# Causal masking of the softmax attention scores moved from TensorE to VectorE

A Trainium2 kernel in raw Bass, reviewed for correctness before it was run.

## The reference

~~~python
import numpy as np
import jax
import jax.numpy as jnp
def _softmax(x, axis=-1):
    return jax.nn.softmax(x, axis=axis)
def _gelu(x):
    return jax.nn.gelu(x, approximate=True)
def _silu(x):
    return jax.nn.silu(x)
def _sigmoid(x):
    return jax.nn.sigmoid(x)
def _layernorm(x, axis=-1, eps=1e-05):
    m = jnp.mean(x, axis=axis, keepdims=True)
    v = jnp.var(x, axis=axis, keepdims=True)
    return (x - m) / jnp.sqrt(v + eps)
def _scatter_add(tgt, idx, src, axis=0):
    return tgt.at[idx].add(src)
def _segment_sum(src, seg, n):
    return jax.ops.segment_sum(src, seg, n)
kernel_name = 'mk_macaron_d2_jaxref_r8_f95d7f'
def setup_inputs(seed: int=0):
    np.random.seed(seed)
    _w = jnp.asarray
    def _L0_attn_setup():
        import jax, jax.numpy as jnp
        import numpy as np
        B, T, D, H, R = (4, 512, 128, 16, 32)
        DH = D // H
        key = jax.random.key(seed)
        ks = jax.random.split(key, 5)
        s = 0.02
        return {'x': jax.random.normal(ks[0], (B, T, D), dtype=jnp.float32), 'Wq': jax.random.normal(ks[1], (D, D), dtype=jnp.float32) * s, 'bq': jnp.zeros((D,), dtype=jnp.float32), 'Wd': jax.random.normal(ks[2], (D, R), dtype=jnp.float32) * s, 'bd': jnp.zeros((R,), dtype=jnp.float32), 'Wu': jax.random.normal(ks[3], (R, 2 * D), dtype=jnp.float32) * s, 'bu': jnp.zeros((2 * D,), dtype=jnp.float32), 'Wo': jax.random.normal(ks[4], (D, D), dtype=jnp.float32) * s, 'bo': jnp.zeros((D,), dtype=jnp.float32)}
    _L0_attn_in = _L0_attn_setup()
    def _L0_ffn_setup():
        import jax, jax.numpy as jnp
        import numpy as np
        D_MODEL = 128
        key = jax.random.key(seed)
        k_x, k_w, k_a1, k_a2 = jax.random.split(key, 4)
        x = jax.random.normal(k_x, (4, 256, D_MODEL), dtype=jnp.float32)
        weight = jax.random.normal(k_w, (D_MODEL, D_MODEL), dtype=jnp.float32) * 0.02
        aux_weight1 = jax.random.normal(k_a1, (D_MODEL, D_MODEL), dtype=jnp.float32) * 0.02
        aux_weight2 = jax.random.normal(k_a2, (D_MODEL, D_MODEL), dtype=jnp.float32) * 0.02
        bias = jnp.zeros((D_MODEL,), dtype=jnp.float32)
        return {'x': x, 'weight': weight, 'aux_weight1': aux_weight1, 'aux_weight2': aux_weight2, 'bias': bias}
    _L0_ffn_in = _L0_ffn_setup()
    def _L1_attn_setup():
        import math
        import jax, jax.numpy as jnp
        import numpy as np
        B, C, D = (4, 256, 128)
        DQ = DV = 64
        H = 16
        key = jax.random.key(seed)
        kx, kq, kk, kv, kw = jax.random.split(key, 5)
        x = jax.random.normal(kx, (B, C, D), dtype=jnp.float32)
        Q = jax.random.normal(kq, (DQ, D, H), dtype=jnp.float32) / math.sqrt(D)
        K = jax.random.normal(kk, (DQ, D, H), dtype=jnp.float32) / math.sqrt(D)
        V = jax.random.normal(kv, (DV, D, H), dtype=jnp.float32) / math.sqrt(D)
        W = jax.random.normal(kw, (D, DV, H), dtype=jnp.float32) / math.sqrt(DV)
        return {'x': x, 'Q': Q, 'K': K, 'V': V, 'W': W}
    _L1_attn_in = _L1_attn_setup()
    def _L1_ffn_setup():
        import jax, jax.numpy as jnp
        import numpy as np
        B, N, D = (4, 256, 128)
        SPARSITY = 0.01
        key = jax.random.key(seed)
        k1, k2, k3 = jax.random.split(key, 3)
        x = jax.random.normal(k1, (B, N, D), dtype=jnp.float32)
        spatial = jax.random.normal(k2, (D, D), dtype=jnp.float32) * 0.02
        freq = jnp.fft.fft(spatial, axis=-1)
        k = int(D * SPARSITY)
        mag = jnp.abs(freq)
        kth = jax.lax.top_k(mag, k)[0][:, -1:]
        w_sparse = jnp.where(mag >= kth, freq, 0.0 + 0j)
        bias = jax.random.normal(k3, (D,), dtype=jnp.float32) * 0.01
        return {'x': x, 'w_freq_real': jnp.real(w_sparse).astype(jnp.float32), 'w_freq_imag': jnp.imag(w_sparse).astype(jnp.float32), 'bias': bias}
    _L1_ffn_in = _L1_ffn_setup()
    _d = {'L0_attn_x': _L0_attn_in['x'], 'L0_attn_Wq': _L0_attn_in['Wq'], 'L0_attn_bq': _L0_attn_in['bq'], 'L0_attn_Wd': _L0_attn_in['Wd'], 'L0_attn_bd': _L0_attn_in['bd'], 'L0_attn_Wu': _L0_attn_in['Wu'], 'L0_attn_bu': _L0_attn_in['bu'], 'L0_attn_Wo': _L0_attn_in['Wo'], 'L0_attn_bo': _L0_attn_in['bo'], 'L0_ffn_weight': _L0_ffn_in['weight'], 'L0_ffn_aux_weight1': _L0_ffn_in['aux_weight1'], 'L0_ffn_aux_weight2': _L0_ffn_in['aux_weight2'], 'L0_ffn_bias': _L0_ffn_in['bias'], 'L1_attn_Q': _L1_attn_in['Q'], 'L1_attn_K': _L1_attn_in['K'], 'L1_attn_V': _L1_attn_in['V'], 'L1_attn_W': _L1_attn_in['W'], 'L1_ffn_w_freq_real': _L1_ffn_in['w_freq_real'], 'L1_ffn_w_freq_imag': _L1_ffn_in['w_freq_imag'], 'L1_ffn_bias': _L1_ffn_in['bias']}
    _x0 = _d['L0_attn_x']
    _d['L0_attn_x'] = jax.random.normal(jax.random.fold_in(jax.random.key(seed), 1), (32, 256, 128), dtype=_x0.dtype)
    del _x0
    return _d
def reference(L0_attn_x, L0_attn_Wq, L0_attn_bq, L0_attn_Wd, L0_attn_bd, L0_attn_Wu, L0_attn_bu, L0_attn_Wo, L0_attn_bo, L0_ffn_weight, L0_ffn_aux_weight1, L0_ffn_aux_weight2, L0_ffn_bias, L1_attn_Q, L1_attn_K, L1_attn_V, L1_attn_W, L1_ffn_w_freq_real, L1_ffn_w_freq_imag, L1_ffn_bias):
    def _L0_attn_ref(x, Wq, bq, Wd, bd, Wu, bu, Wo, bo):
        import jax, jax.numpy as jnp
        import numpy as np
        B, T, D, H, R = (4, 512, 128, 16, 32)
        DH = D // H
        b, t = (x.shape[0], x.shape[1])
        q = (x @ Wq + bq).reshape(b, t, H, DH)
        kv = ((x @ Wd + bd) @ Wu + bu).reshape(b, t, H, 2 * DH)
        k, v = (kv[..., :DH], kv[..., DH:])
        q = jax.nn.elu(q) + 1.0
        k = jax.nn.elu(k) + 1.0
        context = jnp.einsum('bthd,bthe->bhde', k, v)
        out = jnp.einsum('bthd,bhde->bthe', q, context)
        k_sum = k.sum(axis=1)
        z = 1.0 / (jnp.einsum('bthd,bhd->bth', q, k_sum) + 1e-06)
        out = out * z[..., None]
        return out.reshape(b, t, D) @ Wo + bo
    def _L0_ffn_ref(x, weight, aux_weight1, aux_weight2, bias):
        import jax, jax.numpy as jnp
        import numpy as np
        D_MODEL = 128
        h = jnp.einsum('btc,cd->btd', x, weight)
        h = jnp.einsum('btc,cd->btd', h, aux_weight1)
        h = jnp.einsum('btc,cd->btd', h, aux_weight2)
        return jnp.tanh(h + bias)
    def _L1_attn_ref(x, Q, K, V, W):
        import math
        import jax, jax.numpy as jnp
        import numpy as np
        B, C, D = (4, 256, 128)
        DQ = DV = 64
        H = 16
        d_query, d_embed, num_heads = Q.shape
        d_value = V.shape[0]
        sq = math.sqrt(d_query / d_embed)
        sv = math.sqrt(d_value / d_embed)
        q = jnp.einsum('qdh,bcd->bhcq', Q, x) * sq
        k = jnp.einsum('qdh,bcd->bhcq', K, x) * sq
        v = jnp.einsum('vdh,bcd->bhcv', V, x) * sv
        att = jnp.einsum('bhcq,bhCq->bhcC', q, k) / d_query
        T = x.shape[1]
        causal = jnp.arange(T)[:, None] >= jnp.arange(T)[None, :]
        att = jnp.where(causal, att, -jnp.inf)
        p = jax.nn.softmax(att, axis=-1)
        y = jnp.einsum('bhcC,bhCv->bhcv', p, v)
        z = jnp.einsum('dvh,bhcv->bcd', W, y) * (math.sqrt(d_embed / d_value) / num_heads)
        return z
    def _L1_ffn_ref(x, w_freq_real, w_freq_imag, bias):
        import jax, jax.numpy as jnp
        import numpy as np
        B, N, D = (4, 256, 128)
        SPARSITY = 0.01
        w = jax.lax.complex(w_freq_real, w_freq_imag)
        x_freq = jnp.fft.fft(x, axis=-1)
        y_freq = jnp.einsum('bnd,do->bno', x_freq, w)
        y = jnp.real(jnp.fft.ifft(y_freq, axis=-1))
        return y + bias
    x = L0_attn_x
    x = x + 0.5 * _L0_ffn_ref(_layernorm(x, axis=-1), L0_ffn_weight, L0_ffn_aux_weight1, L0_ffn_aux_weight2, L0_ffn_bias)
    x = x + _L0_attn_ref(_layernorm(x, axis=-1), L0_attn_Wq, L0_attn_bq, L0_attn_Wd, L0_attn_bd, L0_attn_Wu, L0_attn_bu, L0_attn_Wo, L0_attn_bo)
    x = x + 0.5 * _L0_ffn_ref(_layernorm(x, axis=-1), L0_ffn_weight, L0_ffn_aux_weight1, L0_ffn_aux_weight2, L0_ffn_bias)
    x = x + 0.5 * _L1_ffn_ref(_layernorm(x, axis=-1), L1_ffn_w_freq_real, L1_ffn_w_freq_imag, L1_ffn_bias)
    x = x + _L1_attn_ref(_layernorm(x, axis=-1), L1_attn_Q, L1_attn_K, L1_attn_V, L1_attn_W)
    x = x + 0.5 * _L1_ffn_ref(_layernorm(x, axis=-1), L1_ffn_w_freq_real, L1_ffn_w_freq_imag, L1_ffn_bias)
    return x
_drawn_inputs = setup_inputs
def setup_inputs(seed=0):
    import zlib
    import numpy as np
    out = dict(_drawn_inputs(seed))
    spreads = {'L0_attn_bq': (0.0, 2.0),
     'L0_attn_bd': (0.0, 0.8),
     'L0_attn_bu': (0.0, 0.306),
     'L0_attn_bo': (0.0, 0.1),
     'L0_ffn_bias': (0.0, 0.1)}
    factors = {'L0_attn_Wq': 25.951,
     'L0_attn_Wd': 8.0,
     'L0_attn_Wu': 8.0,
     'L0_ffn_weight': 4.997,
     'L0_ffn_aux_weight1': 4.945,
     'L0_ffn_aux_weight2': 5.054,
     'L1_attn_Q': 8.0,
     'L1_attn_K': 8.0,
     'L1_ffn_bias': 6.131}
    for name, (base, spread) in spreads.items():
        noise = np.random.default_rng([zlib.crc32(name.encode()), seed]).standard_normal(out[name].shape)
        drawn = base * np.exp(spread * noise) if base else spread * noise
        out[name] = jnp.asarray(drawn.astype(out[name].dtype))
    for name, factor in factors.items():
        out[name] = (out[name] * factor).astype(out[name].dtype)
    return out
~~~

## The kernel before

This version passed the check below.

Parts that the change does not touch are left out, as marked.

~~~python
import concourse.bass as bass
import numpy as np
from concourse import mybir
from contextlib import ExitStack
F32 = mybir.dt.float32
F32R = mybir.dt.float32r
BF16 = mybir.dt.bfloat16
ALU = mybir.AluOpType
ACT = mybir.ActivationFunctionType
AX = mybir.AxisListType
B, T, D = 32, 256, 128
P = 128
TILES = B * T // P
BT = T // P
G = 16
GT = TILES // G
GB = B // G
GW = GT * D
H0, R = 16, 32
E0 = D // H0
H, DQ, DV = 16, 64, 64
PAIRS = H // 2
EPS = 1e-5
Z_EPS = 1e-6
MASKED = -3.0e38
SCORE_SCALE = 1.0 / D
OUT_SCALE = 1.0 / H
LEAD = 3
class Count:
    def __init__(self, i, step=1, base=0):
        self.i, self.step, self.base = i, step, base
    def __add__(self, n):
        return Count(self.i, self.step, self.base + n)
    __radd__ = __add__
    def __sub__(self, n):
        return self + -n
    def __mul__(self, n):
        return Count(self.i, self.step * n, self.base * n)
    __rmul__ = __mul__
def count(n):
    return n.i * n.step + n.base if isinstance(n, Count) else n
def groups(eng, stages):
    def turn(t):
# ... lines 44 to 62 left out
    batch(B - 1, 1, last=True)
def above_0(n):
    return isinstance(n, Count) or n > 0
def build(nc, x, Wq, bq, Wd, bd, Wu, bu, Wo, bo, W1, W2, W3, ffn_bias, Q, K, V, W, w_re, w_im, fft_bias, dft, out):
    ctx = ExitStack()
    with ctx:
        def sb(name, shape, dt=F32):
            return ctx.enter_context(nc.sbuf_tensor(name, shape, dt))
        def sem(name):
            return ctx.enter_context(nc.semaphore(name))
        x_all = sb("x_all", [P, TILES * D])
        ident = sb("ident", [P, P])
        ident_bf = sb("ident_bf", [P, P], BF16)
        mask_bf = sb("mask_bf", [P, 2, P], BF16)
        ones_bf = sb("ones_bf", [P, 512], BF16)
        head_mask = sb("head_mask", [P, 4, P])
        wq_s = sb("wq_s", [P, D]); wd_s = sb("wd_s", [P, R]); wu_s = sb("wu_s", [R, 2 * D])
        bd_s = sb("bd_s", [R, 1]); wo_s = sb("wo_s", [P, D])
        w123_s = sb("w123_s", [P, 3, D]); wre_s = sb("wre_s", [P, D]); wim_s = sb("wim_s", [P, D])
        dft_s = sb("dft_s", [P, 3, D])
        rows = sb("rows", [1, 4 * D + 2 * D])
        BQ, BFFN, BFFT, BO, BU = 0, D, 2 * D, 3 * D, 4 * D
        space = sb("space", [P, 2 * BT * H * DV + 2 * PAIRS * T])
        q_raw, k_raw, v_raw = (space[0:DQ, k * D * H:(k + 1) * D * H] for k in range(3))
        w_raw = space[:, 3 * D * H:3 * D * H + DV * H]
        w_heads = space[:, 3 * D * H + DV * H:3 * D * H + 2 * DV * H]
# ... lines 89 to 92 left out
        bias_bf = sb("bias_bf", [P, 4, 512], BF16)
        biasq_bf = sb("biasq_bf", [P, P], BF16)
        FFN_B, FFT_B, BO_B, KV_B = range(4)
        kvrow = sb("kvrow", [1, 2 * D])
        rest = sb("rest", [1, 2, 512])
        bwide = sb("bwide", [1, 5, 512])
        g_hi = sb("g_hi", [P, H, D], F32R); g_lo = sb("g_lo", [P, H, D], F32R)
        v_hi = sb("v_hi", [P, H * DV], F32R); v_lo = sb("v_lo", [P, H * DV], F32R)
        wz = sb("wz", [P, PAIRS, D])
        half_neg = sb("half_neg", [P, GT]); eps_t = sb("eps_t", [P, GT])
        bst = sb("bst", [P, 2, GT, 6]); mv = sb("mv", [P, 2, GT, 2])
        veps = sb("veps", [P, 2, GT]); rstd = sb("rstd", [P, 2, GT])
        pause = sb("pause", [P, 1])
        xn = sb("xn", [P, 2, GW])
        xT = sb("xT", [P, 2, GW])
        th = sb("th", [P, 2, GW])
        eq = sb("eq", [P, GW]); ek = sb("ek", [P, GT, P])
        phq = sb("phq", [P, 2, GW]); phk = sb("phk", [P, GT, P])
        vones = sb("vones", [P, GT, 2 * P])
        cbd = sb("cbd", [P, GB, 2 * P])
        zr = sb("zr", [P, GW]); yT0 = sb("yT0", [P, GW])
        x_hi = sb("x_hi", [P, 2, T], F32R); x_lo = sb("x_lo", [P, 2, T], F32R)
        u_hi = sb("u_hi", [P, 2, 2, T], F32R); u_lo = sb("u_lo", [P, 2, 2, T], F32R)
        nmax = sb("nmax", [P, 2, 4]); rsum = sb("rsum", [P, 2, 4]); rinv = sb("rinv", [P, 2, 4])
        pr = sb("pr", [P, 2, 2, 3, P])
        pT = sb("pT", [P, 2, 2, 3, P])
        vv = space[:, 0:2 * BT * H * DV].rearrange("p (r t n) -> p r t n", r=2, t=BT)
        yT = space[:, 2 * BT * H * DV:].rearrange("p (r a t) -> p r a t", r=2, a=PAIRS)
        ps = ctx.enter_context(nc.psum_tensor("ps", [P, 8, 512], F32))
        in_first = sem("in_first"); in_rest = sem("in_rest")
        in_small = sem("in_small"); in_qk = sem("in_qk"); in_vw = sem("in_vw")
        pool_const = sem("pool_const"); dve_const = sem("dve_const")
        su_pe = sem("su_pe"); su_ev = sem("su_ev"); su_row = sem("su_row"); su_x = sem("su_x")
        su_hi = sem("su_hi"); su_lo = sem("su_lo"); w_heads_ready = sem("w_heads_ready")
        stats_done = sem("stats_done"); mv_ready = sem("mv_ready")
        pool_step = sem("pool_step"); rstd_ready = sem("rstd_ready")
        xn_ready = sem("xn_ready"); tr_done = sem("tr_done"); xT_ready = sem("xT_ready")
        mm_done = sem("mm_done"); th_ready = sem("th_ready"); x_ready = sem("x_ready")
        q_done = sem("q_done"); kv_done = sem("kv_done"); ek_ready = sem("ek_ready"); eq_ready = sem("eq_ready"); v0_ready = sem("v0_ready"); phi_ready = sem("phi_ready")
        ctx_done = sem("ctx_done"); cbd_ready = sem("cbd_ready"); nd_done = sem("nd_done")
        den_ready = sem("den_ready"); zr_ready = sem("zr_ready"); y0_ready = sem("y0_ready")
        u_done = sem("u_done"); uhi_ready = sem("uhi_ready"); ulo_ready = sem("ulo_ready")
        s_done = sem("s_done"); max_ready = sem("max_ready"); exp_ready = sem("exp_ready")
        rinv_ready = sem("rinv_ready"); pn_ready = sem("pn_ready"); pt_done = sem("pt_done")
        pTa_ready = sem("pTa_ready"); pTb_ready = sem("pTb_ready")
        pv_done = sem("pv_done"); y_ready = sem("y_ready")
        v_done = sem("v_done"); v_ready = sem("v_ready"); w_done = sem("w_done")
        xhi_ready = sem("xhi_ready"); xlo_ready = sem("xlo_ready")
        out_done = sem("out_done")
        block = ctx.enter_context(nc.Block())
        SMALL_LOADS = 16
# ... lines 144 to 147 left out
        LIN_Q, LIN_KV, LIN_C, LIN_N, LIN_D, LIN_O = 1, 2, 4, 5, 6, 7
        kv = ps[:, LIN_KV:LIN_KV + 2, :].rearrange("p b (t n) -> p (b t) n", n=2 * P)
        BANK_OUT = 2
        BANK_U, BANK_S, BANK_X, BANK_T = 0, 1, 5, 6
        y_bank = ps[:, BANK_T + 1, 512 - T:512]
        FFN1, LIN, FFN2, SPEC1, SPEC2 = range(5)
        X_BEFORE = {FFN1: 0, LIN: G, FFN2: 2 * G, SPEC1: 3 * G, SPEC2: 4 * G + B}
        X_SOFT = 4 * G
        LN_SOFT = 4 * G
        def ln_no(phase, g):
            return g + (phase * G if phase < SPEC2 else LN_SOFT + B)
        V_TURN = 4
        @block.sync
        def _(sp):
# ... lines 162 to 166 left out
            sp.dma_start(k_raw, K.rearrange("q d h -> q (d h)")).then_inc(in_qk, 16)
            sp.dma_start(v_raw, V.rearrange("q d h -> q (d h)")).then_inc(in_vw, 16)
            sp.dma_start(w_raw, W.rearrange("d v h -> d (v h)")).then_inc(in_vw, 16)
            with sp.Fori(0, G) as i:
                g = Count(i)
                sp.wait_ge(x_ready, count(g + (X_BEFORE[SPEC2] + 1)))
                sp.dma_start(out[bass.ds(count(g * GB), GB)].rearrange("b (t p) d -> p (b t) d", p=P),
                             xg(g).rearrange("p (t d) -> p t d", d=D)).then_inc(out_done, 16)
            sp.wait_ge(out_done, 16 * G)
        @block.gpsimd
        def _(pool):
            nc.gpsimd.memset(ident[:], 0.0).then_inc(pool_step, 1)
            nc.gpsimd.memset(mask_bf[:], 0.0).then_inc(pool_step, 1)
            nc.gpsimd.memset(head_mask[:], 1.0).then_inc(pool_step, 1)
            nc.gpsimd.memset(half_neg[:], -0.5)
            nc.gpsimd.memset(eps_t[:], EPS)
            nc.gpsimd.memset(ones_bf[:], 1.0)
            nc.gpsimd.memset(vones[:], 1.0)
            pool.wait_ge(pool_step, 3)
            nc.gpsimd.affine_select(out=ident[:], in_=ident[:], compare_op=ALU.not_equal, fill=1.0, base=0,
                                    pattern=[[-1, P]], channel_multiplier=1).then_inc(pool_const, 1)
            nc.gpsimd.affine_select(out=mask_bf[:], in_=mask_bf[:], compare_op=ALU.is_ge, fill=MASKED, base=0,
                                    pattern=[[0, 2], [-1, P]], channel_multiplier=1).then_inc(pool_const, 1)
            hm = head_mask[:].rearrange("p a (h e) -> p (a h) e", e=E0)
            nc.gpsimd.affine_select(out=hm, in_=hm, compare_op=ALU.is_ge, fill=0.0, base=0,
                                    pattern=[[0, 4], [-E0, H0], [0, E0]], channel_multiplier=1).then_inc(pool_step, 1)
            pool.wait_ge(pool_step, 4)
            nc.gpsimd.affine_select(out=hm, in_=hm, compare_op=ALU.is_ge, fill=0.0, base=E0 - 1,
                                    pattern=[[0, 4], [E0, H0], [0, E0]], channel_multiplier=-1).then_inc(pool_const, 1)
            POOL0 = 4
            pool.wait_ge(in_vw, 32)
            nc.gpsimd.tensor_copy(w_heads.rearrange("d (h v) -> d h v", h=H),
                                  w_raw.rearrange("d (v h) -> d h v", h=H)).then_inc(w_heads_ready, 1)
            def inv_std(n, j, w):
                pool.wait_ge(mv_ready, count(n + 1))
                if above_0(n - 1):
                    pool.wait_ge(xn_ready, count(n - 1))
                nc.gpsimd.tensor_tensor(veps[:, j, 0:w], mv[:, j, 0:w, 1], eps_t[:, 0:w], ALU.add).then_inc(pool_step, 1)
                pool.wait_ge(pool_step, count(n + (POOL0 + 1)))
                nc.gpsimd.tensor_tensor(rstd[:, j, 0:w], veps[:, j, 0:w], half_neg[:, 0:w], ALU.pow).then_inc(rstd_ready, 1)
            for phase in (FFN1, LIN, FFN2, SPEC1):
                groups(pool, [(2, lambda g, j: inv_std(ln_no(phase, g), j, GT))])
            def scale_probs(n, j):
                pool.wait_ge(rinv_ready, count(n + 1))
                r = rinv[:, j, :].rearrange("p (h q) -> p h q", h=2)
                nc.gpsimd.tensor_tensor(pr[:, j, :, 0, :], pr[:, j, :, 0, :],
                                        r[:, :, 0:1].to_broadcast([P, 2, P]), ALU.mult)
                nc.gpsimd.tensor_tensor(pr[:, j, :, 1:3, :].rearrange("p h b k -> p h (b k)"),
                                        pr[:, j, :, 1:3, :].rearrange("p h b k -> p h (b k)"),
                                        r[:, :, 1:2].to_broadcast([P, 2, 2 * P]), ALU.mult).then_inc(pn_ready, 1)
            inv_std(LN_SOFT, 0, BT)
            def batch(b, jb, first=False, last=False):
                for p in range(PAIRS):
                    scale_probs(b * PAIRS + p, p % 2)
                    if p == 1 and not last:
                        inv_std(b + (LN_SOFT + 1), 1 - jb, BT)
            batches(pool, batch)
            groups(pool, [(2, lambda g, j: inv_std(ln_no(SPEC2, g), j, GT))])
        @block.vector
        def _(dve):
            nc.vector.memset(bias_bf[:], 0.0)
            nc.vector.memset(biasq_bf[:], 0.0)
            nc.vector.memset(kvrow[:], 0.0).then_inc(dve_const, 1)
            dve.wait_ge(pool_const, 1)
            nc.vector.tensor_copy(ident_bf[:], ident[:]).then_inc(dve_const, 1)
            dve.wait_ge(in_small, 16 * SMALL_LOADS)
            row = [0]
            def rowstep(ins):
                row[0] += 1
                ins.then_inc(su_row, 1)
                dve.wait_ge(su_row, count(row[0]))
            def rep(dst, at, n, times):
                src = rows[0:1, at:at + n].unsqueeze(1).to_broadcast([1, times, n])
                return nc.vector.tensor_copy(dst.rearrange("p (a n) -> p a n", a=times), src)
            rowstep(rep(bwide[:, FFN_B, :], BFFN, D, 4))
            rowstep(rep(bwide[:, FFT_B, :], BFFT, D, 4))
            rowstep(nc.vector.tensor_scalar(bwide[:, FFT_B, :], bwide[:, FFT_B, :], 0.5, None, ALU.mult))
# ... lines 244 to 246 left out
            for s in range(2):
                rowstep(nc.vector.tensor_tensor(kvrow[:, s * D:(s + 1) * D].rearrange("p (h e) -> p h e", e=E0),
                                                ps[0:1, 4, s * D:(s + 1) * D].rearrange("p (h e) -> p h e", e=E0),
                                                bu_kv[:, s], ALU.add))
            rowstep(nc.vector.tensor_scalar(kvrow[:, 0:D], kvrow[:, 0:D], 1.0, None, ALU.add))
            rowstep(nc.vector.tensor_copy(bwide[:, KV_B, :].rearrange("p (a n) -> p a n", a=2),
                                          kvrow[:].unsqueeze(1).to_broadcast([1, 2, 2 * D])))
            rowstep(nc.vector.tensor_scalar(bwide[:, 4, 0:D], rows[:, BQ:BQ + D], 1.0, None, ALU.add))
            for i in range(5):
                n = 512 if i < 4 else D
                dst = bias_bf[:, i, :] if i < 4 else biasq_bf[:]
                cur = bwide[:, i, 0:n]
                for part in range(3):
                    piece = dst[32 * part:32 * part + 1, 0:n]
                    rowstep(nc.vector.tensor_copy(piece, cur))
                    if part < 2:
# ... lines 263 to 265 left out
                        cur = nxt
            nc.vector.memset(kvrow[:, 0:1], 0.0).then_inc(su_x, 1)
            def big_lo():
                for i in range(4):
# ... lines 270 to 274 left out
                for i in range(2):
                    dve.wait_ge(su_hi, count(4 + i + 1))
                    nc.vector.tensor_tensor(v_lo[:, 512 * i:512 * i + 512], ps[:, 4 + i, :],
                                            v_hi[:, 512 * i:512 * i + 512].bitcast(F32), ALU.subtract).then_inc(su_lo, 1)
            big_lo()
            def stats(n, xs, w, j, x_at):
                if above_0(x_at):
                    dve.wait_ge(x_ready, count(x_at))
                for t in range(w):
                    last = nc.vector.bn_stats(bst[:, j, t, :], xs(t))
                last.then_inc(stats_done, 1)
                dve.wait_ge(stats_done, count(n + 1))
                nc.vector.memset(pause[:], 0.0)
                for t in range(w):
                    last = nc.vector.bn_aggr(mv[:, j, t, :], bst[:, j, t, :])
                last.then_inc(mv_ready, 1)
            def normalise(n, xs, w, j):
                dve.wait_ge(rstd_ready, count(n + 1))
                if above_0(n - 1):
                    dve.wait_ge(tr_done, count(n - 1))
                for t in range(w):
                    last = nc.vector.tensor_scalar(xn[:, j, t * D:(t + 1) * D], xs(t), mv[:, j, t, 0:1],
                                                   rstd[:, j, t:t + 1], ALU.subtract, ALU.mult)
                last.then_inc(xn_ready, 1)
            def g_stats(phase):
# ... lines 300 to 305 left out
            def add_tanh(k):
                def f(g, j):
                    dve.wait_ge(th_ready, count(g + (k * G + 1)))
                    nc.vector.scalar_tensor_tensor(out=xg(g), in0=th[:, j, :], scalar=0.5, in1=xg(g),
                                                   op0=ALU.mult, op1=ALU.add).then_inc(x_ready, 1)
                return f
            def add_bank(done, base, bank):
                def f(g, j):
                    dve.wait_ge(done, count(g + (base + 1)))
                    nc.vector.tensor_tensor(xg(g), ps[:, bank(j), :], xg(g), ALU.add).then_inc(x_ready, 1)
                return f
            groups(dve, [(3, g_stats(FFN1)), (2, g_norm(FFN1)), (0, add_tanh(0))])
            def phi_k(g, j):
# ... lines 319 to 321 left out
                nc.vector.scalar_tensor_tensor(out=phk[:], in0=ek[:], scalar=1.0, in1=kv[:, :, 0:P],
                                               op0=ALU.min, op1=ALU.max).then_inc(phi_ready, 1)
            def phi_q(g, j):
                dve.wait_ge(eq_ready, count(g + 1))
                if above_0(g - 1):
                    dve.wait_ge(nd_done, count(g - 1))
                nc.vector.scalar_tensor_tensor(out=phq[:, j, :], in0=eq[:], scalar=1.0, in1=ps[:, LIN_Q, :],
                                               op0=ALU.min, op1=ALU.max).then_inc(phi_ready, 1)
            def context_mask(g, j):
                dve.wait_ge(ctx_done, count(g + 1))
# ... lines 332 to 346 left out
                stats(b + LN_SOFT, lambda t: xb(b, t, 1), BT, j, 4 * G)
            def ln_soft_norm(b, j):
                normalise(b + LN_SOFT, lambda t: xb(b, t, 1), BT, j)
            def x_low(b, j):
                dve.wait_ge(xhi_ready, count(b + 1))
                nc.vector.tensor_tensor(x_lo[:, j, :], ps[:, BANK_X, 0:T], x_hi[:, j, :].bitcast(F32), ALU.subtract).then_inc(xlo_ready, 1)
            def u_low(n, j):
                dve.wait_ge(uhi_ready, count(n + 1))
                if above_0(2 * n - 2):
                    dve.wait_ge(s_done, count(2 * n - 2))
                nc.vector.tensor_tensor(u_lo[:, j].rearrange("p h k -> p (h k)"), ps[:, BANK_U, :],
                                        u_hi[:, j].rearrange("p h k -> p (h k)").bitcast(F32), ALU.subtract).then_inc(ulo_ready, 1)
            def neg_max(n, j):
                out4 = nmax[:, j, :].rearrange("p (h q) -> p h q", h=2)
                dve.wait_ge(s_done, count(2 * n + 1))
                if above_0(2 * n - 2):
                    dve.wait_ge(exp_ready, count(2 * n - 2))
                nc.vector.tensor_reduce(out4[:, :, 0], ps[:, BANK_S + 2 * j, 0:2 * P].rearrange("p (h k) -> p h k", h=2),
                                        AX.X, ALU.max, negate=True).then_inc(max_ready, 1)
                dve.wait_ge(s_done, count(2 * n + 2))
                nc.vector.tensor_reduce(out4[:, :, 1], ps[:, BANK_S + 2 * j + 1, :].rearrange("p (h k) -> p h k", h=2),
                                        AX.X, ALU.max, negate=True).then_inc(max_ready, 1)
            def inv_sum(n, j):
                dve.wait_ge(exp_ready, count(2 * n + 2))
                if above_0(n - 1):
                    dve.wait_ge(pn_ready, count(n - 1))
                nc.vector.reciprocal(rinv[:, j, :], rsum[:, j, :]).then_inc(rinv_ready, 1)
            def probs_T(n, j):
                dve.wait_ge(pt_done, count(n + 1))
                if above_0(n - 1):
                    dve.wait_ge(pv_done, count(n - 1))
                nc.vector.tensor_copy(pT[:, j].rearrange("p h b q -> p (h b q)")[:, 0:512],
                                      ps[:, BANK_T, :]).then_inc(pTa_ready, 1)
            def add_z(b, j):
                dve.wait_ge(w_done, count(b + 1))
                nc.vector.tensor_tensor(xb(b), ps[:, BANK_X, 0:BT * D], xb(b), ALU.add).then_inc(x_ready, 1)
            ln_soft_stats(0, 0)
            ln_soft_norm(0, 0)
            x_low(0, 0)
            u_low(0, 0)
            u_low(1, 1)
            neg_max(0, 0)
            u_low(2, 0)
            neg_max(1, 1)
            def batch(b, jb, first=False, last=False):
                for p in range(PAIRS):
                    n, j = b * PAIRS + p, p % 2
                    inv_sum(n, j)
                    if not (first and p == 0):
                        probs_T(n - 1, 1 - j)
                    if not (last and p >= PAIRS - 3):
                        u_low(n + 3, 1 - j)
                    if not (last and p >= PAIRS - 2):
                        neg_max(n + 2, j)
                    if p == 0 and not last:
                        ln_soft_stats(b + 1, 1 - jb)
                    if p == 1 and not first:
                        add_z(b - 1, 1 - jb)
                    if p == 1 and not last:
                        ln_soft_norm(b + 1, 1 - jb)
                    if p == 2 and not last:
                        x_low(b + 1, 1 - jb)
            batches(dve, batch)
            probs_T(B * PAIRS - 1, 1)
            add_z(B - 1, 1)
            groups(dve, [(3, g_stats(SPEC2)), (2, g_norm(SPEC2)), (0, add_bank(mm_done, 4 * G, lambda j: BANK_OUT + j))])
        @block.scalar
        def _(act):
# ... lines 415 to 460 left out
            def exp_k(g, j):
                act.wait_ge(kv_done, count(g + 1))
                if above_0(2 * g - 1):
                    act.wait_ge(phi_ready, count(2 * g - 1))
                nc.scalar.activation(ek[:], kv[:, :, 0:P], ACT.Exp, bias=-1.0).then_inc(ek_ready, 1)
                if above_0(g):
                    act.wait_ge(ctx_done, count(g))
                nc.scalar.copy(vones[:, :, 0:P], kv[:, :, P:2 * P]).then_inc(v0_ready, 1)
            def exp_q(g, j):
                act.wait_ge(q_done, count(g + 1))
                if above_0(2 * g):
                    act.wait_ge(phi_ready, count(2 * g))
                nc.scalar.activation(eq[:], ps[:, LIN_Q, :], ACT.Exp, bias=-1.0).then_inc(eq_ready, 1)
            def denominator(g, j):
                act.wait_ge(nd_done, count(g + 1))
                if above_0(g):
                    act.wait_ge(y0_ready, count(g))
                nc.scalar.activation(zr[:], ps[:, LIN_D, :], ACT.Identity, bias=Z_EPS).then_inc(den_ready, 1)
            groups(act, [(1, xT_out(FFN1)), (0, tanh(FFN1, 0))])
            groups(act, [(1, exp_q), (1, exp_k), (0, denominator), (2, xT_out(LIN))])
            groups(act, [(1, xT_out(FFN2)), (0, tanh(FFN2, 1))])
            groups(act, [(1, xT_out(SPEC1))])
            def x_high(b, j):
                act.wait_ge(tr_done, count(b + (LN_SOFT + 1)))
                if above_0(2 * PAIRS * (b - 1)):
                    act.wait_ge(s_done, count(2 * PAIRS * (b - 1)))
                nc.scalar.copy(x_hi[:, j, :], ps[:, BANK_X, 0:T]).then_inc(xhi_ready, 1)
            def u_high(n, j):
                act.wait_ge(u_done, count(n + 1))
                if above_0(2 * n - 2):
                    act.wait_ge(s_done, count(2 * n - 2))
                nc.scalar.copy(u_hi[:, j].rearrange("p h k -> p (h k)"), ps[:, BANK_U, :]).then_inc(uhi_ready, 1)
            def exp_tile(n, j, qt):
                act.wait_ge(max_ready, count(2 * n + (1 + qt)))
                if qt == 0:
                    if above_0(n - 1):
                        act.wait_ge(pt_done, count(n - 1))
                    if above_0(n - 1):
                        act.wait_ge(rinv_ready, count(n - 1))
                w = (qt + 1) * P
                for h in range(2):
                    at = 2 * h + qt
                    dst = pr[:, j, h, 0, :] if qt == 0 else pr[:, j, h, 1:3, :].rearrange("p b k -> p (b k)")
                    last = nc.scalar.activation(dst, ps[:, BANK_S + 2 * j + qt, h * w:(h + 1) * w], ACT.Exp,
                                                bias=nmax[:, j, at:at + 1], accum_out=rsum[:, j, at:at + 1])
                last.then_inc(exp_ready, 1)
            def probs_T(n, j):
                act.wait_ge(pt_done, count(n + 1))
                if above_0(n - 1):
                    act.wait_ge(pv_done, count(n - 1))
                nc.scalar.copy(pT[:, j].rearrange("p h b q -> p (h b q)")[:, 512:768], ps[:, BANK_T + 1, 0:256]).then_inc(pTb_ready, 1)
            def values_out(b, j, c):
                act.wait_ge(v_done, count(4 * b + (c + 1)))
                if c == 0:
                    if above_0(PAIRS * (b - 1)):
                        act.wait_ge(pv_done, count(PAIRS * (b - 1)))
                nc.scalar.copy(vv[:, j, c % 2, 512 * (c // 2):512 * (c // 2) + 512], ps[:, BANK_X, :]).then_inc(v_ready, 1)
# ... lines 518 to 555 left out
        def _(pe):
            mm, tr = nc.tensor.matmul, nc.tensor.transpose
            wu_kv = wu_s[:].rearrange("r (h s e) -> r s h e", s=2, e=E0)
            pe.wait_ge(pool_const, 3)
            pe.wait_ge(in_small, 16 * SMALL_LOADS)
            tr(ps[:, 0, 0:D], w123_s[:, 0, :], ident[:])
            tr(ps[:, 0, D:2 * D], w123_s[:, 1, :], ident[:])
            tr(ps[0:R, 0, 2 * D:3 * D], wd_s[:], ident[:]).then_inc(su_pe, 1)
            cos, sin, nsin = (dft_s[:, k, :] for k in range(3))
            mm(ps[:, 1, 0:D], wre_s[:], cos, start=True, stop=False, skip_group_check=True)
            mm(ps[:, 1, 0:D], wim_s[:], sin, start=False, stop=True, skip_group_check=True)
            mm(ps[:, 2, 0:D], wim_s[:], cos, start=True, stop=False, skip_group_check=True)
            mm(ps[:, 2, 0:D], wre_s[:], nsin, start=False, stop=True, skip_group_check=True).then_inc(su_pe, 1)
            pe.wait_ge(su_ev, 1)
            mm(ps[:, 3, 0:D], wt_s[:, 1, :], w123_s[:, 2, :], start=True, stop=True)
# ... lines 571 to 576 left out
            mm(ps[:, 5, 0:D], wt_s[:, 0, :], w23[:], start=True, stop=True)
            mm(ps[:, 6, 0:D], abT[:, 0, :], cos, start=True, stop=False, skip_group_check=True)
            mm(ps[:, 6, 0:D], abT[:, 1, :], sin, start=False, stop=True, skip_group_check=True).then_inc(su_pe, 1)
            pe.wait_ge(in_qk, 32)
            q_h = q_raw.rearrange("q (d h) -> q h d", h=H)
# ... lines 582 to 602 left out
            def transpose(phase):
# ... lines 604 to 618 left out
                return f
            def product(phase, w, bias, freed, before):
                def f(g, j):
                    pe.wait_ge(xT_ready, count(g + (phase * G + 1)))
                    if above_0(g + (before - 1)):
                        pe.wait_ge(freed, count(g + (before - 1)))
                    bank = ps[:, BANK_OUT + j, :]
                    mm(bank, ones_bf[:, 0:P], bias_bf[:, bias, :], start=True, stop=False, skip_group_check=True)
                    for t in range(GT):
                        last = mm(bank[:, t * D:(t + 1) * D], xT[:, j, t * P:(t + 1) * P], w, start=False, stop=True,
                                  skip_group_check=True)
                    last.then_inc(mm_done, 1)
                return f
            groups(pe, [(1, transpose(FFN1)), (0, product(FFN1, wc[:], FFN_B, th_ready, 0))])
            def lin_project(g, j):
# ... lines 634 to 638 left out
                if above_0(g):
                    pe.wait_ge(v0_ready, count(g))
                mm(ps[:, LIN_Q, :], biasq_bf[:], ones_bf[:], start=True, stop=False, skip_group_check=True)
                mm(ps[:, LIN_Q, :], wq_s[:], xT[:, j, :], start=False, stop=True, skip_group_check=True).then_inc(q_done, 1)
                for k in range(2):
                    bank = ps[:, LIN_KV + k, :]
                    mm(bank, ones_bf[:, 0:P], bias_bf[:, KV_B, :], start=True, stop=False, skip_group_check=True)
                    for t in range(2):
                        last = mm(bank[:, t * 2 * D:(t + 1) * 2 * D], xT[:, j, (2 * k + t) * P:(2 * k + t + 1) * P],
                                  wkv[:], start=False, stop=True, skip_group_check=True)
                last.then_inc(kv_done, 1)
            def lin_context(g, j):
# ... lines 651 to 658 left out
            def lin_outputs(g, j):
                pe.wait_ge(cbd_ready, count(g + 1))
                pe.wait_ge(phi_ready, count(2 * g + 2))
                if above_0(g):
                    pe.wait_ge(y0_ready, count(g))
                for bank, at in ((LIN_D, P), (LIN_N, 0)):
                    for b in range(GB):
                        last = mm(ps[:, bank, b * T:(b + 1) * T], cbd[:, b, at:at + P], phq[:, j, b * T:(b + 1) * T],
                                  start=True, stop=True)
                last.then_inc(nd_done, 1)
            def lin_project_out(g, j):
                pe.wait_ge(y0_ready, count(g + 1))
                pe.wait_ge(x_ready, count(g + G))
                mm(ps[:, LIN_O, :], ones_bf[:, 0:P], bias_bf[:, BO_B, :], start=True, stop=False, skip_group_check=True)
                for t in range(GT):
                    last = mm(ps[:, LIN_O, t * D:(t + 1) * D], yT0[:, t * P:(t + 1) * P], wo_s[:], start=False, stop=True,
                              skip_group_check=True)
                last.then_inc(mm_done, 1)
            groups(pe, [(1, lin_project), (0, lin_outputs), (2, transpose(LIN)), (1, lin_context), (0, lin_project_out)])
            groups(pe, [(1, transpose(FFN2)), (0, product(FFN2, wc[:], FFN_B, th_ready, G))])
            groups(pe, [(1, transpose(SPEC1)), (0, product(SPEC1, circ[:], FFT_B, x_ready, 3 * G))])
            def x_transpose(b, j):
                pe.wait_ge(xn_ready, count(b + (LN_SOFT + 1)))
                for t in range(BT):
                    last = tr(ps[:, BANK_X, t * P:(t + 1) * P], xn[:, j, t * D:(t + 1) * D], ident[:])
                last.then_inc(tr_done, 1)
            def u_product(n, h2, jb, j):
                for k in range(2):
                    h = 2 * h2 + k
                    o = ps[:, BANK_U, k * T:(k + 1) * T]
                    mm(o, g_hi[:, h, :], x_hi[:, jb, :], start=True, stop=False, skip_group_check=True)
                    mm(o, g_hi[:, h, :], x_lo[:, jb, :], start=False, stop=False, skip_group_check=True)
                    last = mm(o, g_lo[:, h, :], x_hi[:, jb, :], start=False, stop=True, skip_group_check=True)
                last.then_inc(u_done, 1)
            def scores(n, jb, j):
                pe.wait_ge(ulo_ready, count(n + 1))
                if above_0(2 * n - 3):
                    pe.wait_ge(exp_ready, count(2 * n - 3))
                o = ps[:, BANK_S + 2 * j, 0:2 * P].rearrange("p (h k) -> p h k", h=2)
                uh, ul = (a[:, j, :, 0:P] for a in (u_hi, u_lo))
                xh, xl = x_hi[:, jb, 0:P], x_lo[:, jb, 0:P]
                mm(o, ident_bf[:], mask_bf[:], start=True, stop=False, skip_group_check=True)
                mm(o, xh, uh, start=False, stop=False, skip_group_check=True)
                mm(o, xh, ul, start=False, stop=False, skip_group_check=True)
                mm(o, xl, uh, start=False, stop=True, skip_group_check=True).then_inc(s_done, 1)
                if above_0(2 * n - 2):
                    pe.wait_ge(exp_ready, count(2 * n - 2))
                o = ps[:, BANK_S + 2 * j + 1, :].rearrange("p (h k) -> p h k", h=2)
                uh, ul = u_hi[:, j], u_lo[:, j]
                xh, xl = x_hi[:, jb, P:2 * P], x_lo[:, jb, P:2 * P]
                mm(o, xh, uh, start=True, stop=False, skip_group_check=True)
                mm(o[:, :, P:2 * P], ident_bf[:], mask_bf[:], start=False, stop=False, skip_group_check=True)
                mm(o, xh, ul, start=False, stop=False, skip_group_check=True)
                mm(o, xl, uh, start=False, stop=True, skip_group_check=True).then_inc(s_done, 1)
            def probs_transpose(n, j):
                pe.wait_ge(pn_ready, count(n + 1))
                if above_0(n):
                    pe.wait_ge(pTa_ready, count(n))
                for k in range(6):
                    if k == 4 and above_0(n):
                        pe.wait_ge(pTb_ready, count(n))
                        pe.wait_ge(y_ready, count(n))
                    last = tr(ps[:, BANK_T + k // 4, (k % 4) * P:(k % 4 + 1) * P], pr[:, j, k // 3, k % 3, :], ident[:])
                last.then_inc(pt_done, 1)
            def values(b, j, c):
                at = slice(512 * (c // 2), 512 * (c // 2) + 512)
                tok = slice((c % 2) * P, (c % 2 + 1) * P)
                mm(ps[:, BANK_X, :], x_hi[:, j, tok], v_hi[:, at], start=True, stop=False, skip_group_check=True)
                mm(ps[:, BANK_X, :], x_hi[:, j, tok], v_lo[:, at], start=False, stop=False, skip_group_check=True)
                mm(ps[:, BANK_X, :], x_lo[:, j, tok], v_hi[:, at], start=False, stop=True, skip_group_check=True).then_inc(v_done, 1)
            def products(n, p, jb, j):
                pe.wait_ge(pTa_ready, count(n + 1))
                pe.wait_ge(pTb_ready, count(n + 1))
                for kt in range(BT):
                    for k in range(2):
                        h = 2 * p + k
                        last = mm(y_bank[k * DV:(k + 1) * DV, kt * P:T], vv[:, jb, kt, h * DV:(h + 1) * DV],
                                  pT[:, j, k, 0:2, :] if kt == 0 else pT[:, j, k, 2, :], start=(kt == 0), stop=(kt == 1),
                                  skip_group_check=True)
                last.then_inc(pv_done, 1)
            def project_out(b, j):
# ... lines 740 to 793 left out
_INS = ["L0_attn_x", "L0_attn_Wq", "L0_attn_bq", "L0_attn_Wd", "L0_attn_bd", "L0_attn_Wu", "L0_attn_bu",
# ... lines 795 to 799 left out
def kernel(**inputs):
# ... lines 801 to 804 left out
    for name in _INS:
        a = np.ascontiguousarray(inputs[name])
        arrays[name] = a
        args.append(nc.dram_tensor(name, a.shape, mybir.dt.from_np(a.dtype), kind="ExternalInput").ap())
    arrays["dft"] = dft_tables()
    args.append(nc.dram_tensor("dft", (D, 3 * D), F32, kind="ExternalInput").ap())
    args.append(nc.dram_tensor("out", (B, T, D), F32, kind="ExternalOutput").ap())
# ... lines 812 to 815 left out
~~~

## The change

The scores of the second attention layer used to get their causal mask from an extra bf16 identity matmul into the PSUM group, followed by a negated max reduction on VectorE. This version drops those matmuls and the bf16 constants. VectorE now does one `tensor_tensor_reduce` per head and query tile: it adds an fp32 mask, negates the scores in place in PSUM, and takes the running minimum, which is the negated row maximum. ScalarE then evaluates `Exp` with `scale=-1.0` and that minimum as bias, so the softmax is unchanged while TensorE does less work.

~~~diff
--- before.py
+++ after.py
@@ -71,10 +71,9 @@
         def sem(name):
             return ctx.enter_context(nc.semaphore(name))
         x_all = sb("x_all", [P, TILES * D])
         ident = sb("ident", [P, P])
-        ident_bf = sb("ident_bf", [P, P], BF16)
-        mask_bf = sb("mask_bf", [P, 2, P], BF16)
+        mask = sb("mask", [P, T])
         ones_bf = sb("ones_bf", [P, 512], BF16)
         head_mask = sb("head_mask", [P, 4, P])
         wq_s = sb("wq_s", [P, D]); wd_s = sb("wd_s", [P, R]); wu_s = sb("wu_s", [R, 2 * D])
         bd_s = sb("bd_s", [R, 1]); wo_s = sb("wo_s", [P, D])
@@ -101,9 +100,9 @@
         wz = sb("wz", [P, PAIRS, D])
         half_neg = sb("half_neg", [P, GT]); eps_t = sb("eps_t", [P, GT])
         bst = sb("bst", [P, 2, GT, 6]); mv = sb("mv", [P, 2, GT, 2])
         veps = sb("veps", [P, 2, GT]); rstd = sb("rstd", [P, 2, GT])
-        pause = sb("pause", [P, 1])
+        pause = sb("pause", [P, 5])
         xn = sb("xn", [P, 2, GW])
         xT = sb("xT", [P, 2, GW])
         th = sb("th", [P, 2, GW])
         eq = sb("eq", [P, GW]); ek = sb("ek", [P, GT, P])
@@ -112,17 +111,17 @@
         cbd = sb("cbd", [P, GB, 2 * P])
         zr = sb("zr", [P, GW]); yT0 = sb("yT0", [P, GW])
         x_hi = sb("x_hi", [P, 2, T], F32R); x_lo = sb("x_lo", [P, 2, T], F32R)
         u_hi = sb("u_hi", [P, 2, 2, T], F32R); u_lo = sb("u_lo", [P, 2, 2, T], F32R)
-        nmax = sb("nmax", [P, 2, 4]); rsum = sb("rsum", [P, 2, 4]); rinv = sb("rinv", [P, 2, 4])
+        neg_max = sb("neg_max", [P, 2, 4]); rsum = sb("rsum", [P, 2, 4]); rinv = sb("rinv", [P, 2, 4])
         pr = sb("pr", [P, 2, 2, 3, P])
         pT = sb("pT", [P, 2, 2, 3, P])
         vv = space[:, 0:2 * BT * H * DV].rearrange("p (r t n) -> p r t n", r=2, t=BT)
         yT = space[:, 2 * BT * H * DV:].rearrange("p (r a t) -> p r a t", r=2, a=PAIRS)
         ps = ctx.enter_context(nc.psum_tensor("ps", [P, 8, 512], F32))
         in_first = sem("in_first"); in_rest = sem("in_rest")
         in_small = sem("in_small"); in_qk = sem("in_qk"); in_vw = sem("in_vw")
-        pool_const = sem("pool_const"); dve_const = sem("dve_const")
+        pool_const = sem("pool_const");
         su_pe = sem("su_pe"); su_ev = sem("su_ev"); su_row = sem("su_row"); su_x = sem("su_x")
         su_hi = sem("su_hi"); su_lo = sem("su_lo"); w_heads_ready = sem("w_heads_ready")
         stats_done = sem("stats_done"); mv_ready = sem("mv_ready")
         pool_step = sem("pool_step"); rstd_ready = sem("rstd_ready")
@@ -175,19 +174,19 @@
             sp.wait_ge(out_done, 16 * G)
         @block.gpsimd
         def _(pool):
             nc.gpsimd.memset(ident[:], 0.0).then_inc(pool_step, 1)
-            nc.gpsimd.memset(mask_bf[:], 0.0).then_inc(pool_step, 1)
+            nc.gpsimd.memset(mask[:], 0.0).then_inc(pool_step, 1)
             nc.gpsimd.memset(head_mask[:], 1.0).then_inc(pool_step, 1)
             nc.gpsimd.memset(half_neg[:], -0.5)
             nc.gpsimd.memset(eps_t[:], EPS)
             nc.gpsimd.memset(ones_bf[:], 1.0)
             nc.gpsimd.memset(vones[:], 1.0)
             pool.wait_ge(pool_step, 3)
             nc.gpsimd.affine_select(out=ident[:], in_=ident[:], compare_op=ALU.not_equal, fill=1.0, base=0,
                                     pattern=[[-1, P]], channel_multiplier=1).then_inc(pool_const, 1)
-            nc.gpsimd.affine_select(out=mask_bf[:], in_=mask_bf[:], compare_op=ALU.is_ge, fill=MASKED, base=0,
-                                    pattern=[[0, 2], [-1, P]], channel_multiplier=1).then_inc(pool_const, 1)
+            nc.gpsimd.affine_select(out=mask[:], in_=mask[:], compare_op=ALU.is_ge, fill=MASKED, base=P,
+                                    pattern=[[-1, T]], channel_multiplier=1).then_inc(pool_const, 1)
             hm = head_mask[:].rearrange("p a (h e) -> p (a h) e", e=E0)
             nc.gpsimd.affine_select(out=hm, in_=hm, compare_op=ALU.is_ge, fill=0.0, base=0,
                                     pattern=[[0, 4], [-E0, H0], [0, E0]], channel_multiplier=1).then_inc(pool_step, 1)
             pool.wait_ge(pool_step, 4)
@@ -225,11 +224,9 @@
         @block.vector
         def _(dve):
             nc.vector.memset(bias_bf[:], 0.0)
             nc.vector.memset(biasq_bf[:], 0.0)
-            nc.vector.memset(kvrow[:], 0.0).then_inc(dve_const, 1)
-            dve.wait_ge(pool_const, 1)
-            nc.vector.tensor_copy(ident_bf[:], ident[:]).then_inc(dve_const, 1)
+            nc.vector.memset(kvrow[:], 0.0)
             dve.wait_ge(in_small, 16 * SMALL_LOADS)
             row = [0]
             def rowstep(ins):
                 row[0] += 1
@@ -283,9 +280,9 @@
                 for t in range(w):
                     last = nc.vector.bn_stats(bst[:, j, t, :], xs(t))
                 last.then_inc(stats_done, 1)
                 dve.wait_ge(stats_done, count(n + 1))
-                nc.vector.memset(pause[:], 0.0)
+                nc.vector.memset(pause[:, 4:5], 0.0)
                 for t in range(w):
                     last = nc.vector.bn_aggr(mv[:, j, t, :], bst[:, j, t, :])
                 last.then_inc(mv_ready, 1)
             def normalise(n, xs, w, j):
@@ -355,18 +352,22 @@
                 if above_0(2 * n - 2):
                     dve.wait_ge(s_done, count(2 * n - 2))
                 nc.vector.tensor_tensor(u_lo[:, j].rearrange("p h k -> p (h k)"), ps[:, BANK_U, :],
                                         u_hi[:, j].rearrange("p h k -> p (h k)").bitcast(F32), ALU.subtract).then_inc(ulo_ready, 1)
-            def neg_max(n, j):
-                out4 = nmax[:, j, :].rearrange("p (h q) -> p h q", h=2)
+            def mask_scores(n, j):
                 dve.wait_ge(s_done, count(2 * n + 1))
                 if above_0(2 * n - 2):
                     dve.wait_ge(exp_ready, count(2 * n - 2))
-                nc.vector.tensor_reduce(out4[:, :, 0], ps[:, BANK_S + 2 * j, 0:2 * P].rearrange("p (h k) -> p h k", h=2),
-                                        AX.X, ALU.max, negate=True).then_inc(max_ready, 1)
-                dve.wait_ge(s_done, count(2 * n + 2))
-                nc.vector.tensor_reduce(out4[:, :, 1], ps[:, BANK_S + 2 * j + 1, :].rearrange("p (h k) -> p h k", h=2),
-                                        AX.X, ALU.max, negate=True).then_inc(max_ready, 1)
+                for qt in range(2):
+                    w = (qt + 1) * P
+                    if qt == 1:
+                        dve.wait_ge(s_done, count(2 * n + 2))
+                    nc.vector.memset(pause[:, 2 * j + qt:2 * j + qt + 1], 0.0)
+                    for h in range(2):
+                        o = ps[:, BANK_S + 2 * j + qt, h * w:(h + 1) * w]
+                        last = nc.vector.tensor_tensor_reduce(o, o, mask[:, T - w:T], -1.0, -MASKED, ALU.add, ALU.min,
+                                                              neg_max[:, j, 2 * h + qt:2 * h + qt + 1])
+                    last.then_inc(max_ready, 1)
             def inv_sum(n, j):
                 dve.wait_ge(exp_ready, count(2 * n + 2))
                 if above_0(n - 1):
                     dve.wait_ge(pn_ready, count(n - 1))
@@ -384,11 +385,11 @@
             ln_soft_norm(0, 0)
             x_low(0, 0)
             u_low(0, 0)
             u_low(1, 1)
-            neg_max(0, 0)
+            mask_scores(0, 0)
             u_low(2, 0)
-            neg_max(1, 1)
+            mask_scores(1, 1)
             def batch(b, jb, first=False, last=False):
                 for p in range(PAIRS):
                     n, j = b * PAIRS + p, p % 2
                     inv_sum(n, j)
@@ -396,9 +397,9 @@
                         probs_T(n - 1, 1 - j)
                     if not (last and p >= PAIRS - 3):
                         u_low(n + 3, 1 - j)
                     if not (last and p >= PAIRS - 2):
-                        neg_max(n + 2, j)
+                        mask_scores(n + 2, j)
                     if p == 0 and not last:
                         ln_soft_stats(b + 1, 1 - jb)
                     if p == 1 and not first:
                         add_z(b - 1, 1 - jb)
@@ -501,9 +502,9 @@
                 for h in range(2):
                     at = 2 * h + qt
                     dst = pr[:, j, h, 0, :] if qt == 0 else pr[:, j, h, 1:3, :].rearrange("p b k -> p (b k)")
                     last = nc.scalar.activation(dst, ps[:, BANK_S + 2 * j + qt, h * w:(h + 1) * w], ACT.Exp,
-                                                bias=nmax[:, j, at:at + 1], accum_out=rsum[:, j, at:at + 1])
+                                                bias=neg_max[:, j, at:at + 1], scale=-1.0, accum_out=rsum[:, j, at:at + 1])
                 last.then_inc(exp_ready, 1)
             def probs_T(n, j):
                 act.wait_ge(pt_done, count(n + 1))
                 if above_0(n - 1):
@@ -696,19 +697,17 @@
                     pe.wait_ge(exp_ready, count(2 * n - 3))
                 o = ps[:, BANK_S + 2 * j, 0:2 * P].rearrange("p (h k) -> p h k", h=2)
                 uh, ul = (a[:, j, :, 0:P] for a in (u_hi, u_lo))
                 xh, xl = x_hi[:, jb, 0:P], x_lo[:, jb, 0:P]
-                mm(o, ident_bf[:], mask_bf[:], start=True, stop=False, skip_group_check=True)
-                mm(o, xh, uh, start=False, stop=False, skip_group_check=True)
+                mm(o, xh, uh, start=True, stop=False, skip_group_check=True)
                 mm(o, xh, ul, start=False, stop=False, skip_group_check=True)
                 mm(o, xl, uh, start=False, stop=True, skip_group_check=True).then_inc(s_done, 1)
                 if above_0(2 * n - 2):
                     pe.wait_ge(exp_ready, count(2 * n - 2))
                 o = ps[:, BANK_S + 2 * j + 1, :].rearrange("p (h k) -> p h k", h=2)
                 uh, ul = u_hi[:, j], u_lo[:, j]
                 xh, xl = x_hi[:, jb, P:2 * P], x_lo[:, jb, P:2 * P]
                 mm(o, xh, uh, start=True, stop=False, skip_group_check=True)
-                mm(o[:, :, P:2 * P], ident_bf[:], mask_bf[:], start=False, stop=False, skip_group_check=True)
                 mm(o, xh, ul, start=False, stop=False, skip_group_check=True)
                 mm(o, xl, uh, start=False, stop=True, skip_group_check=True).then_inc(s_done, 1)
             def probs_transpose(n, j):
                 pe.wait_ge(pn_ready, count(n + 1))
~~~

## The check

The check is the build for the chip, then a run in the instruction-level simulator with its race detector on. The run must end, and the outputs must be finite and agree with the reference within bounds. The ways it can end:

A. it passes
B. a data race: two accesses to the same memory (SBUF, PSUM or DRAM) that nothing orders, a PSUM bank conflict among them
C. a semaphore race: a wait that different increments can meet, or an increment or clear that is not ordered with a wait and can change what the wait sees
D. deadlock or hang: instructions wait on each other for ever, whether the build finds the cycle, the simulator stops, or the run times out
E. NaN or inf turns up in an output or on the way
F. wrong values: finite, but they differ from the reference by more than the check allows
G. a read of memory that was never written or still holds another tile's data, or an access out of bounds
H. the build refuses the kernel: no space, an operand or instruction that the hardware rules do not allow, or a check of the builder such as low-precision accumulation
I. the chip stops the program with an error

## The review, before the run

**Mask contents.** `affine_select` keeps an element where `P + p - k >= 0`, over `[P, T]`.
- For `qt=1`, `w=256` and the slice is `mask[:, 0:256]`, so keys `k <= 128 + p` stay. That is correct for query `128 + p`.
- For `qt=0` the slice is `mask[:, 128:256]`. With `k = 128 + k'` the test becomes `p - k' >= 0`, which is also correct.

**Arithmetic.** Read as `out = (in0 op0 in1) * scale`, reduced by `op1` from `scalar`, the bank holds `-(s + m)`.
- The minimum starts at 3.0e38 and gives `-max(s + m)`. Every row has at least one allowed key, so the start value never wins.
- `Exp(-1.0 * o + neg_max)` equals `exp(s + m - max)`.
- Masked entries are about 3.0e38 in the bank, below the fp32 maximum of 3.4e38. Their exponent is about -3e38 and gives 0.

**Score banks 1 to 4.** PE writes, DVE rewrites in place, ACT reads.
- PE to DVE: `s_done` reaches `2n+1`, then `2n+2`, and DVE waits for each before touching that bank.
- DVE to ACT: `last.then_inc(max_ready, 1)` follows the `h=1` instruction, so there are two increments per `n`. `exp_tile` waits for `2n+1+qt`.
- Back to PE at `n+2`: PE waits for `exp_ready` at `2n+1` for the first bank and `2n+2` for the second. ACT has read by then, and DVE's in-place write came before that read.
- While ACT reads `qt=0`, DVE works on `qt=1` in a different bank, so there is no collision.

**PSUM accumulation.** Removing the mask matmul makes `mm(o, xh, uh, start=True, ...)` first in the `qt=0` group. It covers the same 256 columns. The `qt=1` group already opened that way.

**`neg_max` reuse.** DVE at `n` first waits for `exp_ready` at `2n-2`, so both exponentials of `n-2` have read this ring slot. The four columns `2h+qt` are distinct.

**`pause`.** Column `2j+qt` is rewritten only at `n+2`. That write lies behind the chain `max_ready`, ACT, `exp_ready`. Column 4 belongs to `stats` alone, as the whole tile did before.

**Mask visibility on DVE.** The direct `dve.wait_ge(pool_const, 1)` is gone.
- PE still waits for `pool_const` 3, which includes the mask's increment. DVE consumes PE results from setup onward, and `head_mask` already depends on this path.
- `rstd_ready` from the Pool queue comes later still.

**Removed `dve_const`.** Every visible use is gone. The `kvrow` memset is followed by several `rowstep` instructions with waits on `su_row` before `kvrow` is written again. The `bias_bf` memset already relied on such later completions. A wait on `dve_const` in an omitted line would be a name error. The sequence of `rowstep`, `su_pe` and `su_x` leaves little reason for one.

**Names.** The three calls become `mask_scores`, and the function does not share its name with the tensor `neg_max`. The visible `nmax` uses are replaced.

**Operands.** The instruction has one PSUM input, one SBUF input and an fp32 PSUM output. The Trainium skill's PSUM page allows VectorE at most one tensor input from PSUM and requires 4-byte writes, and both hold. `in0`, `in1` and `out` are all `[P, w]`, and the accumulator is `[P, 1]`.

**Space.** `mask` takes 1024 bytes per partition against 768 for the two bf16 constants, and `pause` grows by 16 bytes. The visible tensors sum to about 186 KB, leaving room for a few small omitted ones under the roughly 208 KiB usable.

**Deadlock.** No wait changed its order or threshold in the loop, and the memsets wait for nothing.

**Least trusted place.** The call `tensor_tensor_reduce(o, o, mask[:, T - w:T], -1.0, -MASKED, ALU.add, ALU.min, ...)` deserves the least trust. The positional order of scale and start value, the support for `min`, and whether the scale precedes the reduction are not visible here. The matching `scale=-1.0` in `Exp` suggests that the documented meaning was followed.

A 83%, B 4%, C 1%, D 1%, E 2%, F 3%, G 1%, H 4%, I 1%

Forecast: A

## The result

The version passed the check.

## An earlier try

An earlier version of this change failed with a data race:

~~~text
RaceCondition: Single-core race (core 0)
WRITE(pause) without proper synchronization with prior op WRITE(pause) which is DVE instruction #1041, but this WRITE is only synchronized with DVE instructions through #1039.
Prior Instruction I-1905 : DVE Memset wait:S[s_done]>=1 out=[dt.float32@pause_set:[[1, 128], [1, 1]]] mode=Const constant=0 
Current Instruction I-1909 : DVE Memset wait:S[s_done]>=2 out=[dt.float32@pause_set:[[1, 128], [1, 1]]] mode=Const constant=0 
~~~

From that version to this one:

~~~diff
--- before.py
+++ after.py
@@ -95,19 +95,19 @@
         kvrow = sb("kvrow", [1, 2 * D])
         rest = sb("rest", [1, 2, 512])
         bwide = sb("bwide", [1, 5, 512])
         g_hi = sb("g_hi", [P, H, D], F32R); g_lo = sb("g_lo", [P, H, D], F32R)
         v_hi = sb("v_hi", [P, H * DV], F32R); v_lo = sb("v_lo", [P, H * DV], F32R)
         wz = sb("wz", [P, PAIRS, D])
         half_neg = sb("half_neg", [P, GT]); eps_t = sb("eps_t", [P, GT])
         bst = sb("bst", [P, 2, GT, 6]); mv = sb("mv", [P, 2, GT, 2])
         veps = sb("veps", [P, 2, GT]); rstd = sb("rstd", [P, 2, GT])
-        pause = sb("pause", [P, 1])
+        pause = sb("pause", [P, 5])
         xn = sb("xn", [P, 2, GW])
         xT = sb("xT", [P, 2, GW])
         th = sb("th", [P, 2, GW])
         eq = sb("eq", [P, GW]); ek = sb("ek", [P, GT, P])
         phq = sb("phq", [P, 2, GW]); phk = sb("phk", [P, GT, P])
         vones = sb("vones", [P, GT, 2 * P])
         cbd = sb("cbd", [P, GB, 2 * P])
         zr = sb("zr", [P, GW]); yT0 = sb("yT0", [P, GW])
         x_hi = sb("x_hi", [P, 2, T], F32R); x_lo = sb("x_lo", [P, 2, T], F32R)
@@ -275,19 +275,19 @@
                                             v_hi[:, 512 * i:512 * i + 512].bitcast(F32), ALU.subtract).then_inc(su_lo, 1)
             big_lo()
             def stats(n, xs, w, j, x_at):
                 if above_0(x_at):
                     dve.wait_ge(x_ready, count(x_at))
                 for t in range(w):
                     last = nc.vector.bn_stats(bst[:, j, t, :], xs(t))
                 last.then_inc(stats_done, 1)
                 dve.wait_ge(stats_done, count(n + 1))
-                nc.vector.memset(pause[:], 0.0)
+                nc.vector.memset(pause[:, 4:5], 0.0)
                 for t in range(w):
                     last = nc.vector.bn_aggr(mv[:, j, t, :], bst[:, j, t, :])
                 last.then_inc(mv_ready, 1)
             def normalise(n, xs, w, j):
                 dve.wait_ge(rstd_ready, count(n + 1))
                 if above_0(n - 1):
                     dve.wait_ge(tr_done, count(n - 1))
                 for t in range(w):
                     last = nc.vector.tensor_scalar(xn[:, j, t * D:(t + 1) * D], xs(t), mv[:, j, t, 0:1],
@@ -355,19 +355,19 @@
                                         u_hi[:, j].rearrange("p h k -> p (h k)").bitcast(F32), ALU.subtract).then_inc(ulo_ready, 1)
             def mask_scores(n, j):
                 dve.wait_ge(s_done, count(2 * n + 1))
                 if above_0(2 * n - 2):
                     dve.wait_ge(exp_ready, count(2 * n - 2))
                 for qt in range(2):
                     w = (qt + 1) * P
                     if qt == 1:
                         dve.wait_ge(s_done, count(2 * n + 2))
-                    nc.vector.memset(pause[:], 0.0)
+                    nc.vector.memset(pause[:, 2 * j + qt:2 * j + qt + 1], 0.0)
                     for h in range(2):
                         o = ps[:, BANK_S + 2 * j + qt, h * w:(h + 1) * w]
                         last = nc.vector.tensor_tensor_reduce(o, o, mask[:, T - w:T], -1.0, -MASKED, ALU.add, ALU.min,
                                                               neg_max[:, j, 2 * h + qt:2 * h + qt + 1])
                     last.then_inc(max_ready, 1)
             def inv_sum(n, j):
                 dve.wait_ge(exp_ready, count(2 * n + 2))
                 if above_0(n - 1):
                     dve.wait_ge(pn_ready, count(n - 1))
~~~

## Why

**The scratch column `pause` is the place the runs decide.** The earlier try cleared the whole `[P, 1]` tile with `nc.vector.memset(pause[:], 0.0)` before each query tile. It failed on two of those clears, one waiting for `s_done` 1 and the next for `s_done` 2. With waits at `2 * n + 1` and `2 * n + 2`, both belong to `n = 0`, `qt` 0 and 1.

The wait on `s_done` orders the second clear only after what PE itself had waited for. `scores(0)` waits for `ulo_ready` 1, which is `u_low(0, 0)`. In DVE order come `u_low(0, 0)`, `u_low(1, 1)`, then the first clear. If the clear is #1041, then `u_low(0, 0)` is #1039, and "only synchronized with DVE instructions through #1039" fits. Program order on one engine did not count as order between the two writes.

The passing version writes `pause[:, 2 * j + qt:2 * j + qt + 1]`, so `qt` 0 and 1, and both values of `j`, use four different columns. A column returns at `n + 2`, where `dve.wait_ge(exp_ready, count(2 * n - 2))` asks for `2n + 2`. ACT reaches that count after waiting for `max_ready` at `2n + 2`, which DVE raises after both clears of `n`. Columns indexed by `qt` alone would bring a column back at `n = 1`, where no `exp_ready` wait is emitted (not run).

Column 4 belongs to `stats`. Each write there follows a wait on `stats_done`, raised by a `bn_stats` of the same call. That `bn_stats` comes after the previous write of the column.

**Score banks.** DVE overwrites the scores in place and raises `max_ready` only on the `h = 1` instruction. ACT waits for `2 * n + (1 + qt)`. PE reuses the banks after `exp_ready` reaches `2n - 3` and `2n - 2`, which are the two exponentials of `n - 2`. An increment after `h = 0` would let ACT read a half that DVE still writes (not run).

The negated scores stay in the bank, but `mm(o, xh, uh, start=True, ...)` now opens the first group and covers every column. With `start=False` the new scores could have been added to old contents (not run).

**Mask.** `base=P` keeps `k <= 128 + p`, and `mask[:, T - w:T]` shifts this to `k' <= p` for the first query tile. The printed DVE wait for `pool_const` is gone, but its first read of `mask` follows an `s_done` increment. PE raises that after `pe.wait_ge(pool_const, 3)`.

**Numbers.** The minimum of `-(s + m)` starts at 3.0e38, above any unmasked value. Masked entries stay finite at about 3.0e38, and `scale=-1.0` sends them to exponentials of zero. Starting from `MASKED` instead would win every minimum and turn every exponential of the row to zero (not run). Without `scale=-1.0`, masked entries would overflow (not run).

**Not settled.** The race report names one pair, so it does not show whether the shared column had others. No run leaves the clears out, so what the clear is needed for is not shown. The argument order of `tensor_tensor_reduce` is never printed; the correct output supports the reading above.

## On a chip

The pass does not show that the chip gives the same result when `tensor_tensor_reduce` overwrites its own PSUM input while accumulating the minimum; nothing shown covers that. The score banks are kept apart by the waits on `s_done`, `max_ready` and `exp_ready`; the PSUM page of the Trainium skill says that a collision between two engines there raises an error and mostly spoils the data.

## The review in hindsight

The forecast was right. The step that decided it is this one: "Column `2j+qt` is rewritten only at `n+2`. That write lies behind the chain `max_ready`, ACT, `exp_ready`." In the earlier try the one column was rewritten within the same `n`, before any such chain, and the review found the order without seeing that try.

One statement is right but leans on the version before. "Column 4 belongs to `stats` alone, as the whole tile did before" states who owns the column but not what orders its successive writes. Ownership by one engine is no order here, as the earlier failure shows. The line `dve.wait_ge(stats_done, count(n + 1))` closes it.

The review placed least trust in the call's argument order, which no printed line settles. It gave `pause` a step of its own but did not single it out as a risk; `pause` was where the earlier try had broken.

## What to carry to other kernels

When a scratch tile is written from a new place, check the write against the previous write of the same bytes, even on one engine and even if nobody reads the tile. Follow the semaphore waited for back to the last instruction of this engine that it covers: here an `s_done` wait covered too little, and the version with separate columns and a return wait two trips later passed the check. When an engine rewrites PSUM in place, check also that the next matmul group there opens with `start=True`.
